# A change to a kernel

A Trainium2 kernel in raw Bass. Each change is traced through the code before it is run; then its result is given, and at the end why.

## The inputs

The reference program's inputs, by name, type and shape:

~~~text
x: float32 [1, 64, 512]
ctx_4096: float32 [1, 6272, 512]
mask_BxSxS2_ff0: float32 [1, 64, 6272]
L0_xattn_wq: float32 [512, 4096]
L0_xattn_wk: float32 [512, 1024]
L0_xattn_wv: float32 [512, 1024]
L0_xattn_wo: float32 [4096, 512]
L0_attn_w1: float32 [512, 512]
L0_attn_w2: float32 [512, 512]
L0_attn_b2: float32 [512]
L0_attn_sparse_mask: float32 [512, 512]
L0_ffn_W_res: float32 [16, 512]
L0_ffn_W_pre: float32 [4, 512]
L0_ffn_W_post: float32 [4, 512]
L0_ffn_H_res_base: float32 [4, 4]
L0_ffn_H_pre_base: float32 [4]
L0_ffn_H_post_base: float32 [4]
L0_ffn_gate: float32 [1]
L0_ffn_W_branch: float32 [128, 128]
~~~

## The kernel

This version passes the check below. Parts that the changes do not touch are left out, as marked.

~~~python
from contextlib import ExitStack
import concourse.bass as bass
from concourse import mybir
F32 = mybir.dt.float32
F32R = mybir.dt.float32r
ALU = mybir.AluOpType
ACT = mybir.ActivationFunctionType
AX_X = mybir.AxisListType.X
P = 128
D = 512
DC = D // P
TOK = 64
KEYS = 6272
HQ, HKV, DH = 32, 8, 128
HALF = DH // 2
KT = 7
BK = KT * P
NB = KEYS // BK
HB = BK // 2
UNITS = HKV // 2
QC = HQ // HKV * TOK
PIECES = 4
SCALE = float(DH) ** -0.5
EPS = 1e-5
RMS_EPS = 1.1920929e-07
# ... lines 26 to 34 stand in the diff
SC = 2 * DH
STAGED = [p for k in range(HKV) for p in (("wv" if k % 2 else "wk", k // 2), ("wq", 2 * k), ("wq", 2 * k + 1))]
def place_of(n):
    return n if n < 6 else 6 + (n - 6) % 3
# ... lines 39 to 44 left out
def perceiver(nc, A):
    with ExitStack() as ctx:
        def sb(name, shape, dt=F32):
            return ctx.enter_context(nc.sbuf_tensor(name, shape, dt))
        def ps(name, shape):
            return ctx.enter_context(nc.psum_tensor(name, shape, F32))
        def sem(name):
            return ctx.enter_context(nc.semaphore(name))
        base = -(-nc.sbuf_base // 32) * 32
        at = [base]
# ... lines 55 to 58 left out
        def place(name, shape, dt, where):
            return nc.alloc_sbuf_tensor_at(name, shape, dt, offset=where)
        R_WK_HI, R_WK_LO, R_WV_HI, R_WV_LO = (region(4 * DC * HKV * DH) for _ in range(4))
        R_CT_HI, R_CT_LO = (region(4 * DC * BK) for _ in range(2))
        R_V = region(4 * 2 * KT * 2 * DH)
        R_S = region(4 * 4 * BK)
        R_PT = region(4 * 2 * 2 * 2 * QC)
        R_ACC = region(4 * HKV * QC)
        R_RAW = region(4 * KT * DC * P)
# ... lines 68 to 80 left out
        acc = place("acc", [P, HKV, QC], F32, R_ACC)
        ctx_raw = place("ctx_raw", [P, KT, DC, P], F32, R_RAW)
        STAGE_AT = [R_V, R_V + 4096, R_V + 8192, R_PT, R_PT + 4096, R_S + 4 * 2 * BK, R_RAW, R_RAW + 4096, R_RAW + 8192]
        stage = [place(f"stage{i}", [P, DC, SC], F32, a) for i, a in enumerate(STAGE_AT)]
        w1_sb = place("w1_sb", [P, DC, D], F32, R_WK_HI)
# ... lines 86 to 94 stand in the diff
        qt_hi = sb("qt_hi", [P, HQ * TOK], F32R)
        qt_lo = sb("qt_lo", [P, HQ * TOK], F32R)
        mask_sb = sb("mask_sb", [P, BK])
# ... lines 98 to 103 left out
        ident = sb("ident", [P, P])
        x_sb = sb("x_sb", [TOK, D])
        xn = sb("xn", [TOK, D])
        xnT = sb("xnT", [P, DC, TOK])
        qtab = sb("qtab", [P, 2, TOK])
        bnst = sb("bnst", [TOK, 6])
        mv = sb("mv", [TOK, 4])
# ... lines 111 to 117 left out
        l_inv = sb("l_inv", [P, 16])
        b2_sb = sb("b2_sb", [TOK, D])
        wf_sb = sb("wf_sb", [P, DC, 24])
# ... lines 121 to 144 stand in the diff
        x2 = place("x2", [TOK, D], F32, R_S + 2048)
        xf = place("xf", [TOK, D], F32, R_S + 4096)
        t0 = place("t0", [TOK, D], F32, R_S + 6144)
        ob = place("ob", [TOK, D], F32, R_S + 8192)
# ... lines 149 to 154 stand in the diff
        p_o = ps("p_o", [P, 512])
        p_f = ps("p_f", [P, 512])
        x_loaded = sem("x_loaded")
        ident_loaded = sem("ident_loaded")
        qtab_loaded = sem("qtab_loaded")
        tail_loaded = sem("tail_loaded")
        stage_loaded = [sem(f"stage_loaded{i}") for i in range(len(STAGE_AT))]
        ctx_loaded = [sem(f"ctx_loaded{t}") for t in range(KT)]
# ... lines 163 to 166 left out
        wo_loaded = [sem(f"wo_loaded{i}") for i in range(4)]
        w_hi_ready = sem("w_hi_ready")
        w_lo_ready = sem("w_lo_ready")
        ctx_hi_ready = sem("ctx_hi_ready")
        ctx_lo_ready = sem("ctx_lo_ready")
# ... lines 172 to 185 left out
        scores_masked = sem("scores_masked")
# ... lines 187 to 196 left out
        factor_spread = sem("factor_spread")
        acc_scaled = sem("acc_scaled")
        acc_added = sem("acc_added")
        acc_cleared = sem("acc_cleared")
        const_ready = sem("const_ready")
        dve_step = sem("dve_step")
        act_step = sem("act_step")
        pool_step = sem("pool_step")
        pe_step = sem("pe_step")
        out_stored = sem("out_stored")
        sk_shifted = sem("sk_shifted")
        sk_exp = sem("sk_exp")
        sk_summed = sem("sk_summed")
# ... lines 210 to 218 stand in the diff
        DVE_X1 = DVE_LINV + 1
        DVE_VAR2, DVE_XN2, DVE_XNT2 = DVE_X1 + 3, DVE_X1 + 4, DVE_X1 + 5
# ... lines 221 to 237 stand in the diff
            def load_stage(n):
                kind, i = STAGED[n]
                k, r = divmod(n, 3)
                if 6 <= n < 9:
                    sp.wait_ge(ctx_hi_ready, KT)
                    sp.wait_ge(ctx_lo_ready, KT)
                elif n >= 9 and r == 0:
                    sp.wait_ge(w_hi_ready, k)
                    sp.wait_ge(w_lo_ready, k)
                elif n >= 9:
                    sp.wait_ge(q_projected, 2 * (k - 1) + r)
# ... lines 249 to 251 left out
            def load_rope(b):
                need(sp, k_products, 16 * b)
                sp.dma_start(cos_sb[:, :], A["cosT"][:, bass.ds(b * BK, BK)]).then_inc(rope_loaded, 16)
                sp.dma_start(sin_sb[:, :], A["sinT"][:, bass.ds(b * BK, BK)]).then_inc(rope_loaded, 16)
# ... lines 256 to 266 left out
            sp.dma_start(x_sb[:, :], A["x"]).then_inc(x_loaded, 16)
# ... lines 268 to 270 left out
            sp.dma_start(ident[:, :], A["ident"]).then_inc(ident_loaded, 16)
# ... lines 272 to 276 left out
            sp.dma_start(qtab[:, :, :], A["qrope"]).then_inc(qtab_loaded, 16)
            load_stage(1)
            load_stage(2)
            load_stage(3)
# ... lines 281 to 287 stand in the diff
            load_ctx(1, 6)
            sp.wait_ge(w_hi_ready, HKV)
            sp.wait_ge(w_lo_ready, HKV)
            for t in range(2):
                load_ctx(1, t)
            sp.wait_ge(q_projected, 2 * HKV)
            for t in range(2, 6):
                load_ctx(1, t)
            load_mask(1)
            with sp.Fori(2, NB) as b:
                load_rope(b)
# ... lines 299 to 313 stand in the diff
        def split_matmul(out, w_hi, w_lo, x_hi, x_lo, start, stop):
            nc.tensor.matmul(out, w_hi, x_hi, start=start, stop=False)
            nc.tensor.matmul(out, w_hi, x_lo, start=False, stop=False)
            return nc.tensor.matmul(out, w_lo, x_hi, start=False, stop=stop)
        def pe_project_k(pe, b, g, i):
            u = UNITS * b + g
            head, half = 2 * g + i // 2, i % 2
# ... lines 321 to 324 left out
            if i < 2 and g == 0:
                tiles = KT * b + (i + 1) * KT // 2 + 1 - i
                pe.wait_ge(ctx_hi_ready, tiles)
                pe.wait_ge(ctx_lo_ready, tiles)
# ... lines 329 to 375 left out
        def pe_spread(pe, h, s, g, src):
            for i in range(2):
                col = 2 * (2 * g + s) + i
                last = nc.tensor.transpose(p_f[:, i * P:(i + 1) * P], src[:, col:col + 1].to_broadcast([P, P]), ident[:, :])
            last.then_inc(factor_spread, 1)
# ... lines 381 to 389 left out
        def pe_pv(pe, h, s, p, v_count):
            pe.wait_ge(pt_lo_ready, 4 * h + p + 1)
            if p == 0:
                need(pe, acc_added, h)
            pe.wait_ge(v_lo_ready, v_count + p + 1)
            for j, t in enumerate(piece_tiles(p)):
                w = slice(s * DH, (s + 1) * DH)
                last = split_matmul(p_o[:, 0:QC], v_hi[:, t, w], v_lo[:, t, w], pt_hi[:, p % 2, j, :], pt_lo[:, p % 2, j, :],
                                    t == 0, t == KT - 1)
            last.then_inc(pv_done, 1)
        def pe_slot(pe, b, g, s, prev=True, last=False):
# ... lines 401 to 403 left out
            v_count = 4 * u if s else 4 * (u - 1)
# ... lines 405 to 440 left out
        def pe_mix(pe, i):
# ... lines 442 to 445 left out
            else:
                pe.wait_ge(dve_step, DVE_MIX + i - 1)
# ... lines 448 to 450 left out
            last.then_inc(pe_step, 1)
        @block.tensor
        def _(pe):
            pe.wait_ge(dve_step, DVE_XN)
# ... lines 455 to 457 left out
            last.then_inc(pe_step, 1)
            for i in range(2):
                pe_project_k(pe, 0, 0, i)
            pe.wait_ge(dve_step, DVE_XNT)
# ... lines 462 to 464 left out
            def pe_block(b, first=False, last=False):
                for g in range(UNITS):
                    for s in range(2):
                        pe_slot(pe, b, g, s, prev=not (first and g == 0 and s == 0), last=last)
            pe_block(0, first=True)
# ... lines 470 to 500 stand in the diff
                last.then_inc(pe_step, 1)
            pe.wait_ge(dve_step, DVE_XN2)
            transpose_rows(xn)
            pe.wait_ge(dve_step, DVE_XNT2)
# ... lines 505 to 523 stand in the diff
            need(act, pv_done, 4 * (2 * u - 1) + i + 1)
            n = len(piece_tiles(i)) * 2 * DH
            nc.scalar.activation(v_hi[:, 2 * i:2 * i + len(piece_tiles(i)), :].rearrange("p t n -> p (t n)"),
                                 p_kv[i % 2][:, 0:n], ACT.Copy).then_inc(v_hi_ready, 1)
        def act_k_hi(act, b, g, i):
# ... lines 529 to 531 left out
            nc.scalar.activation(kt_hi[:, i // 2, f * HB:(f + 1) * HB], rc[:, i % 2, 0:HB], ACT.Copy).then_inc(k_hi_ready, 1)
        def act_pt_hi(act, h, p):
# ... lines 534 to 536 left out
            nc.scalar.activation(pt_hi[:, p % 2, :, :].rearrange("p t n -> p (t n)")[:, 0:n], p_t[p % 2][:, 0:n],
                                 ACT.Copy).then_inc(pt_hi_ready, 1)
        def act_exp(act, b, g, s, i):
            n = 2 * (2 * (UNITS * b + g) + s) + i
            col = 2 * (2 * g + s) + i
            act.wait_ge(max_dropped, n + 1)
            nc.scalar.activation(fac[:, col:col + 1], m_drop[:, col:col + 1], ACT.Exp).then_inc(factor_ready, 1)
            act.wait_ge(max_negated, n + 1)
            nc.scalar.activation(scores[:, 2 * s + i, :], scores[:, 2 * s + i, :], ACT.Exp, bias=m_neg[:, col:col + 1],
                                 accum_out=rsum[:, col:col + 1]).then_inc(probs_ready, 1)
        @block.scalar
        def _(act):
            def w_hi(k):
                n = 3 * k
                act.wait_ge(stage_loaded[place_of(n)], 16 * turn_of(n))
                dst = (wv_hi if k % 2 else wk_hi)[:, :, k // 2 * SC:(k // 2 + 1) * SC]
# ... lines 553 to 620 left out
                act_block(b)
            act_block(NB - 1, last=True)
            for p in range(PIECES):
# ... lines 624 to 635 stand in the diff
                with act.Fori(0, SINK) as it:
                    for r in range(2):
                        act.wait_ge(sk_shifted, 2 * it + r + 1)
                        nc.scalar.activation(ee[:, :], tt[:, :], ACT.Exp).then_inc(sk_exp, 1)
                        act.wait_ge(sk_summed, 2 * it + r + 1)
                        nc.scalar.activation(lns[:, :], sm4[:, :], ACT.Ln).then_inc(sk_ln, 1)
                act.wait_ge(sk_shifted, 2 * SINK + 1)
                nc.scalar.activation(hres[:, :], tt[:, :], ACT.Exp).then_inc(sk_exp, 1)
        @block.gpsimd
        def _(pool):
            def w_lo(k):
                n = 3 * k
                cols = slice(k // 2 * SC, (k // 2 + 1) * SC)
                hi, lo = (wv_hi, wv_lo) if k % 2 else (wk_hi, wk_lo)
                pool.wait_ge(stage_loaded[place_of(n)], 16 * turn_of(n))
                pool.wait_ge(w_hi_ready, k + 1)
                nc.gpsimd.tensor_tensor(lo[:, :, cols], stage[place_of(n)][:, :, :], hi[:, :, cols].bitcast(F32),
                                        ALU.subtract).then_inc(w_lo_ready, 1)
            def rotate_q(k):
                pool.wait_ge(q_products, k + 1)
                nc.gpsimd.tensor_tensor(rq[:, :], rq[:, :], rqs[:, :], ALU.add).then_inc(q_rotated, 1)
# ... lines 657 to 674 left out
            nc.gpsimd.tensor_tensor(mv[:, 2:3], mv[:, 1:2], mv[:, 3:4], ALU.pow).then_inc(pool_step, 1)
# ... lines 676 to 695 left out
                for g in range(UNITS):
                    for i in range(4):
                        rotate(b + 1 if g == UNITS - 1 else b, (g + 1) % UNITS, i)
# ... lines 699 to 714 stand in the diff
                step(nc.vector.bn_aggr(mv[:, 0:2], bnst[:, :]))
                step(nc.vector.tensor_scalar(mv[:, 1:2], mv[:, 1:2], EPS, None, ALU.add), var_at)
            def normalise(dst, src, pool_at, at):
                dve.wait_ge(pool_step, pool_at)
                step(nc.vector.tensor_scalar(dst[:, :], src[:, :], mv[:, 0:1], mv[:, 2:3], ALU.subtract, ALU.mult), at)
            def ctx_lo(b, t):
                dve.wait_ge(ctx_hi_ready, KT * b + t + 1)
                dve.wait_ge(ctx_loaded[t], 16 * (b + 1))
                k = slice(t * P, (t + 1) * P)
                nc.vector.tensor_tensor(ct_lo[:, :, k], ctx_raw[:, t, :, :], ct_hi[:, :, k].bitcast(F32), ALU.subtract
                                        ).then_inc(ctx_lo_ready, 1)
            def q_rope(k):
# ... lines 727 to 732 left out
                for dst, frm, tab in ((rq, slice(0, P), 0), (rqs, slice(0, HALF), 1), (rqs, slice(HALF, P), 1)):
                    src = frm if tab == 0 else slice(HALF - frm.start, P + HALF - frm.stop)
# ... lines 735 to 738 left out
            def k_rope(b, g, i):
# ... lines 740 to 745 left out
                src = p_kv[i % 2]
# ... lines 747 to 758 left out
            def pt_low(h, p):
                dve.wait_ge(pt_hi_ready, 4 * h + p + 1)
                n = len(piece_tiles(p)) * QC
                nc.vector.tensor_tensor(pt_lo[:, p % 2, :, :].rearrange("p t n -> p (t n)")[:, 0:n], p_t[p % 2][:, 0:n],
                                        pt_hi[:, p % 2, :, :].bitcast(F32).rearrange("p t n -> p (t n)")[:, 0:n],
                                        ALU.subtract).then_inc(pt_lo_ready, 1)
            def mask_scores(b, g, s, i):
                h = 2 * (UNITS * b + g) + s
                n = 2 * h + i
                col = 2 * (2 * g + s) + i
# ... lines 769 to 776 left out
                nc.vector.tensor_tensor_reduce(out=scores[:, 2 * s + i, :].rearrange("p (f n) -> p f n", f=2),
                                               in0=p_s[:, :, 0:HB], in1=mask_sb[:, :].rearrange("p (f n) -> p f n", f=2),
                                               scale=1.0, scalar=m_run[:, c], op0=ALU.add, op1=ALU.max,
                                               accum_out=m_run[:, c]).then_inc(scores_masked, 1)
                dve.wait_ge(scores_masked, n + 1)
                dve.wait_ge(max_kept, n + 1)
                nc.vector.tensor_tensor(m_drop[:, c], m_old[:, c], m_run[:, c], ALU.subtract).then_inc(max_dropped, 1)
                nc.vector.tensor_scalar(m_neg[:, c], m_run[:, c], -1.0, None, ALU.mult).then_inc(max_negated, 1)
            def keep_sums(h, g, s):
# ... lines 786 to 789 left out
                nc.vector.tensor_tensor(l_run[:, c], l_run[:, c], fac[:, c], ALU.mult).then_inc(sums_kept, 1)
                dve.wait_ge(sums_kept, 2 * h + 1)
                nc.vector.tensor_tensor(l_run[:, c], l_run[:, c], rsum[:, c], ALU.add).then_inc(sums_kept, 1)
            def acc_scale(h, head):
                dve.wait_ge(factor_spread, h + 1)
                need(dve, acc_added, h)
                nc.vector.tensor_tensor(acc[:, head, :], acc[:, head, :], p_f[:, 0:QC], ALU.mult).then_inc(acc_scaled, 1)
            def acc_add(h, head):
                dve.wait_ge(pv_done, 4 * h + 4)
                dve.wait_ge(acc_scaled, h + 1)
# ... lines 800 to 806 stand in the diff
            step(nc.vector.tensor_copy(xnT[:, :, :].rearrange("p c n -> p (c n)"), p_o[:, 0:DC * TOK]), DVE_XNT)
            for t in range(4, KT):
                ctx_lo(0, t)
# ... lines 810 to 815 left out
            nc.vector.memset(acc[:, :, :].rearrange("p h n -> p (h n)"), 0.0).then_inc(acc_cleared, 1)
# ... lines 817 to 863 left out
            def dve_block(b, first=False, last=False):
                for g in range(UNITS):
                    for s in range(2):
                        dve_slot(b, g, s, prev=not (first and g == 0 and s == 0), last=last)
            dve_block(0, first=True)
            with dve.Fori(1, NB - 1) as b:
# ... lines 870 to 980 stand in the diff
                        nc.vector.tensor_reduce(mx4[:, :], t_in, AX_X, ALU.max).then_inc(sk_state, 1)
                        dve.wait_ge(sk_state, done + 2)
                        nc.vector.tensor_tensor(t_in, t_in, outer(mx4), ALU.subtract).then_inc(sk_shifted, 1)
                        dve.wait_ge(sk_exp, 2 * it + r + 1)
                        nc.vector.tensor_reduce(sm4[:, :], e_in, AX_X, ALU.add).then_inc(sk_summed, 1)
                        dve.wait_ge(sk_ln, 2 * it + r + 1)
# ... lines 987 to 1010 stand in the diff
    inv = (np.float32(1.0) / np.power(np.float32(10000.0), np.arange(0, DH, 2, dtype=np.float32) / np.float32(DH))).astype(np.float32)
    ang = (np.arange(KEYS, dtype=np.float32)[:, None] * inv[None, :]).astype(np.float64)
    return np.cos(ang).astype(np.float32), np.sin(ang).astype(np.float32)
def kernel(x, ctx_4096, mask_BxSxS2_ff0, L0_xattn_wq, L0_xattn_wk, L0_xattn_wv, L0_xattn_wo, L0_attn_w1, L0_attn_w2,
# ... lines 1015 to 1020 left out
    rows = lambda a, n: np.broadcast_to(np.asarray(a).reshape(1, -1), (n, np.asarray(a).size))
    arrays = {
        "x": np.asarray(x)[0],
        "ctxT": np.asarray(ctx_4096)[0].T,
        "mask": np.asarray(mask_BxSxS2_ff0)[0],
        "wq": L0_xattn_wq, "wk": L0_xattn_wk, "wv": L0_xattn_wv, "wo": L0_xattn_wo,
        "w1": L0_attn_w1, "w2t": np.asarray(L0_attn_w2).T, "b2": rows(L0_attn_b2, TOK), "smask": L0_attn_sparse_mask,
        "wffn": np.concatenate([np.asarray(L0_ffn_W_res), np.asarray(L0_ffn_W_pre), np.asarray(L0_ffn_W_post)]).T,
# ... lines 1029 to 1035 stand in the diff
    }
    arrays = {k: np.ascontiguousarray(v) for k, v in arrays.items()}
    nc = bacc.Bacc("TRN2", target_bir_lowering=False, num_devices=1, dynamic_dma_scratch_size=4096)
    A = {k: nc.dram_tensor(f"in_{k}", v.shape, mybir.dt.from_np(v.dtype), kind="ExternalInput").ap()
         for k, v in arrays.items()}
    A["out"] = nc.dram_tensor("out_x", (TOK, D), F32, kind="ExternalOutput").ap()
# ... lines 1042 to 1044 left out
~~~

## The check

Each version is built for the chip and then run in the instruction-level simulator with its race detector on. The run must end, and the outputs must be finite and agree with the reference within bounds. A version can fail by a data race, a semaphore race, a deadlock, NaN or inf, wrong values, a read of memory that it has not written, or a refusal by the build. The simulator fills memory that was never written with NaN and refuses most reads of bytes that still belong to an earlier tile.

## Change 1, to the kernel above

~~~diff
--- before.py
+++ after.py
@@ -26,9 +26,9 @@
 NS = 4
 SINK = 50
 INV_TAU = 10.0
-SINK_UNROLL = 5
-Z_SPREAD_MAX = 150.0
-SUM_MAX = 1e25
+SINK_UNROLL = 7
+assert (SINK - 1) % SINK_UNROLL == 0
+SPREAD_MAX = 64.0
 assert NB * BK == KEYS and UNITS == 4
 def piece_tiles(p):
     return range(2 * p, min(2 * p + 2, KT))
@@ -86,9 +86,9 @@
         w2t_sb = place("w2t_sb", [P, DC, D], F32, R_WK_HI + 4 * DC * D)
         smask_sb = place("smask_sb", [P, DC, D], F32, R_WK_LO)
         mixw = place("mixw", [P, DC, D], F32, R_WK_LO + 4 * DC * D)
-        wo_sb = [place("wo0", [P, 8, D], F32, R_WV_HI), place("wo1", [P, 8, D], F32, R_WV_LO),
-                 place("wo2", [P, 14, D], F32, R_CT_HI), place("wo3", [P, 2, D], F32, R_RAW)]
-        WO_FIRST = [0, 8, 16, 30, 32]
+        wo_sb = [place("wo0", [P, 7, D], F32, R_RAW), place("wo1", [P, 8, D], F32, R_WV_HI),
+                 place("wo2", [P, 8, D], F32, R_WV_LO), place("wo3", [P, 9, D], F32, R_CT_HI)]
+        WO_FIRST = [0, 7, 15, 23, 32]
         assert R_CT_LO == R_CT_HI + 4 * 7 * D
         kt_hi = sb("kt_hi", [P, 2, BK], F32R)
         kt_lo = sb("kt_lo", [P, 2, BK], F32R)
@@ -121,24 +121,25 @@
         hb_sb = sb("hb_sb", [TOK, 24])
         gate_sb = sb("gate_sb", [TOK, 1])
         wb_sb = sb("wb_sb", [P, P])
-        eye_sb = sb("eye_sb", [TOK, 16])
-        half_sb = sb("half_sb", [TOK, 1])
         lg = sb("lg", [TOK, 24])
         zz = sb("zz", [TOK, 16])
         tt = sb("tt", [TOK, 16])
         ee = sb("ee", [TOK, 16])
         uu = sb("uu", [TOK, 4])
         vv = sb("vv", [TOK, 4])
+        mx6 = sb("mx6", [TOK, 6])
         mx4 = sb("mx4", [TOK, 4])
         sm4 = sb("sm4", [TOK, 4])
         lns = sb("lns", [TOK, 4])
+        sh = sb("sh", [TOK, 24])
+        hp = sb("hp", [TOK, 8])
         hres = sb("hres", [TOK, 16])
-        hp = sb("hp", [TOK, 16])
+        hsum = sb("hsum", [TOK, 4])
         kk = sb("kk", [TOK, 16])
-        zlim = sb("zlim", [TOK, 8])
-        sums = sb("sums", [TOK, 2 * SINK_UNROLL, NS])
-        sums_max = sb("sums_max", [TOK, 2 * SINK_UNROLL, NS])
-        sums_min = sb("sums_min", [TOK, 2 * SINK_UNROLL, NS])
+        hg = sb("hg", [TOK, 16])
+        gg = sb("gg", [TOK, 4])
+        zlim = sb("zlim", [TOK, 4])
+        sums = sb("sums", [TOK, NS])
         wide = sb("wide", [1, 2])
         wide_flag = sb("wide_flag", [1, 1], mybir.dt.int32)
         x1 = place("x1", [TOK, D], F32, R_S)
@@ -149,6 +150,7 @@
         xpre = place("xpre", [TOK, P], F32, R_S + 10240)
         ybr = place("ybr", [TOK, P], F32, R_S + 10752)
         xpT = place("xpT", [P, TOK], F32, R_S + 11264)
+        t1 = place("t1", [TOK, D], F32, R_S + 11520)
         p_s = ps("p_s", [P, 2, 512])
         p_t = [ps(f"p_t{i}", [P, 512]) for i in range(2)]
         p_kv = [ps(f"p_kv{i}", [P, 512]) for i in range(2)]
@@ -210,9 +212,10 @@
         sk_ln = sem("sk_ln")
         sk_state = sem("sk_state")
         sk_linear = sem("sk_linear")
-        sk_limits = sem("sk_limits")
+        inv_spread = sem("inv_spread")
+        acc_normal = sem("acc_normal")
         PE_XNT, PE_MIX = 1, 5
-        PE_Y, PE_X1T, PE_Z, PE_XNT3, PE_LOGITS, PE_XPT, PE_BR, PE_WIDE = 6, 7, 8, 9, 10, 11, 12, 13
+        PE_Y, PE_X1T, PE_Z, PE_XNT3, PE_LOGITS, PE_WIDE, PE_XPT, PE_BR = 6, 7, 8, 9, 10, 11, 12, 13
         DVE_VAR, DVE_XN, DVE_XNT = 3, 4, 5
         DVE_MIX = 7
         DVE_LINV = DVE_MIX + 4 + 1
@@ -221,17 +224,17 @@
         DVE_Z = DVE_XNT2 + 1
         DVE_X2 = DVE_Z + 1
         DVE_VAR3, DVE_XF = DVE_X2 + 3, DVE_X2 + 4
-        DVE_MS, DVE_XRMS, DVE_XNT3 = DVE_XF + 2, DVE_XF + 3, DVE_XF + 4
-        DVE_LG = DVE_XNT3 + 1
-        DVE_PMAX = DVE_LG + 2
-        DVE_ZS = DVE_PMAX + 6
-        DVE_PRE = DVE_ZS + 3
-        DVE_XPRE = DVE_PRE + 4
-        DVE_XPT = DVE_XPRE + 1
-        DVE_YBR = DVE_XPT + 1
-        DVE_BOUND = DVE_YBR + 9
-        DVE_FLAG = DVE_BOUND + 2
-        DVE_END = DVE_FLAG + 4 + 5 * NS
+        DVE_SQ, DVE_XNT3, DVE_MS = DVE_XF + 1, DVE_XF + 2, DVE_XF + 3
+        DVE_GATE = DVE_MS + 3
+        DVE_LG = DVE_GATE + 1
+        DVE_SHIFT = DVE_LG + 2
+        DVE_SPREAD = DVE_SHIFT + 3
+        DVE_HP = DVE_SPREAD + 3
+        DVE_FLAG = DVE_HP + 2
+        DVE_HG = DVE_FLAG + 1
+        DVE_END = DVE_HG + 3 * NS
+        ACT_GELU, ACT_GATE, ACT_K, ACT_HP, ACT_XPT, ACT_YBR = 1, 2, 3, 4, 5, 6
+        POOL_RSTD1, POOL_RSTD2, POOL_RSTD3, POOL_RRMS, POOL_XPRE, POOL_BASE, POOL_END = 2, 3, 4, 5, 8, 12, 16
         block = ctx.enter_context(nc.Block())
         @block.sync
         def _(sp):
@@ -281,7 +284,7 @@
             load_mask(0)
             for n in range(4, len(STAGED)):
                 load_stage(n)
-            for dst, src in ((b2_sb, "b2"), (hb_sb, "hbase"), (gate_sb, "gate"), (wb_sb, "wbranch"), (eye_sb, "eye")):
+            for dst, src in ((b2_sb, "b2"), (hb_sb, "hbase"), (gate_sb, "gate"), (wb_sb, "wbranch")):
                 sp.dma_start(dst[:, :], A[src]).then_inc(tail_loaded, 16)
             sp.dma_start(wf_sb[:, :, :], A["wffn"].rearrange("(c p) n -> p c n", p=P)).then_inc(tail_loaded, 16)
             load_rope(1)
@@ -299,15 +302,21 @@
                 for t in range(KT):
                     load_ctx(b, t)
                 load_mask(b)
+            def load_wo(i):
+                a, z = WO_FIRST[i], WO_FIRST[i + 1]
+                sp.dma_start(wo_sb[i][:, :, :], A["wo"][a * P:z * P, :].rearrange("(h p) n -> p h n", p=P)
+                             ).then_inc(wo_loaded[i], 16)
+            sp.wait_ge(ctx_hi_ready, KT * NB)
+            sp.wait_ge(ctx_lo_ready, KT * NB)
+            load_wo(0)
             sp.wait_ge(k_projected, 16 * NB)
             sp.dma_start(w1_sb[:, :, :], A["w1"].rearrange("(c p) n -> p c n", p=P)).then_inc(w12_loaded, 16)
             sp.dma_start(w2t_sb[:, :, :], A["w2t"].rearrange("(c p) n -> p c n", p=P)).then_inc(w12_loaded, 16)
             sp.dma_start(smask_sb[:, :, :], A["smask"].rearrange("(c p) n -> p c n", p=P)).then_inc(smask_loaded, 16)
             sp.wait_ge(v_projected, 16 * NB)
-            for i in range(4):
-                a, z = WO_FIRST[i], WO_FIRST[i + 1]
-                sp.dma_start(wo_sb[i][:, :, :], A["wo"][a * P:z * P, :].rearrange("(h p) n -> p h n", p=P)
-                             ).then_inc(wo_loaded[i], 16)
+            for i in range(1, 4):
+                load_wo(i)
+            sp.wait_ge(pool_step, POOL_END)
             sp.wait_ge(dve_step, DVE_END)
             sp.dma_start(A["out"], ob[:, :]).then_inc(out_stored, 16)
             sp.wait_ge(out_stored, 16)
@@ -470,31 +479,50 @@
             with pe.Fori(1, NB - 1) as b:
                 pe_block(b)
             pe_block(NB - 1, last=True)
+            def inv_spread_pair(k):
+                if k < 2:
+                    pe.wait_ge(dve_step, DVE_LINV)
+                    pe.wait_ge(scores_masked, 16 * NB)
+                else:
+                    pe.wait_ge(acc_normal, k - 1)
+                for i in range(4):
+                    col = 4 * k + i
+                    last = nc.tensor.transpose(p_s[:, k % 2, i * P:(i + 1) * P],
+                                               l_inv[:, col:col + 1].to_broadcast([P, P]), ident[:, :])
+                last.then_inc(inv_spread, 1)
+            def project_out(first, end):
+                for hq in range(first, end):
+                    i = max(j for j in range(4) if WO_FIRST[j] <= hq)
+                    if hq == 0:
+                        pe.wait_ge(dve_step, DVE_MIX + 3)
+                    if hq == WO_FIRST[i]:
+                        pe.wait_ge(wo_loaded[i], 16)
+                    if hq % 8 == 0:
+                        pe.wait_ge(acc_normal, hq // 8 + 1)
+                    last = nc.tensor.matmul(p_kv[0][0:TOK, :], acc[:, hq // 4, (hq % 4) * TOK:(hq % 4 + 1) * TOK],
+                                            wo_sb[i][:, hq - WO_FIRST[i], :], start=(hq == 0), stop=(hq == HQ - 1))
+                return last
             h = 8 * NB - 1
+            v_count = 16 * NB - 4
             pe_transpose_probs(pe, h, 1, 0)
             pe.wait_ge(factor_ready, 2 * h + 2)
             pe.wait_ge(acc_scaled, h)
             pe_spread(pe, h, 1, UNITS - 1, fac)
             pe_transpose_probs(pe, h, 1, 1)
-            pe_pv(pe, h, 1, 0, 16 * NB - 4)
+            inv_spread_pair(0)
+            inv_spread_pair(1)
+            pe_pv(pe, h, 1, 0, v_count)
             pe_transpose_probs(pe, h, 1, 2)
-            pe_pv(pe, h, 1, 1, 16 * NB - 4)
+            project_out(0, 2)
+            pe_pv(pe, h, 1, 1, v_count)
             pe_transpose_probs(pe, h, 1, 3)
-            pe_pv(pe, h, 1, 2, 16 * NB - 4)
-            pe_pv(pe, h, 1, 3, 16 * NB - 4)
-            pe.wait_ge(dve_step, DVE_LINV)
-            for g in range(HKV):
-                pe.wait_ge(acc_scaled, 8 * NB + g)
-                pe_spread(pe, None, g % 2, g // 2, l_inv)
-            for hq in range(HQ):
-                i = max(j for j in range(4) if WO_FIRST[j] <= hq)
-                if hq == WO_FIRST[i]:
-                    pe.wait_ge(wo_loaded[i], 16)
-                if hq % 4 == 0:
-                    pe.wait_ge(acc_scaled, 8 * NB + hq // 4 + 1)
-                last = nc.tensor.matmul(p_o[0:TOK, :], acc[:, hq // 4, (hq % 4) * TOK:(hq % 4 + 1) * TOK],
-                                        wo_sb[i][:, hq - WO_FIRST[i], :], start=(hq == 0), stop=(hq == HQ - 1))
-            last.then_inc(pe_step, 1)
+            project_out(2, 4)
+            pe_pv(pe, h, 1, 2, v_count)
+            pe_pv(pe, h, 1, 3, v_count)
+            inv_spread_pair(2)
+            project_out(4, 8)
+            inv_spread_pair(3)
+            project_out(8, HQ).then_inc(pe_step, 1)
             def transpose_rows(src):
                 for c in range(DC):
                     last = nc.tensor.transpose(p_f[:, c * TOK:(c + 1) * TOK], src[:, c * P:(c + 1) * P], ident[0:TOK, 0:TOK])
@@ -505,19 +533,19 @@
             for c in range(DC):
                 last = nc.tensor.matmul(p_o[0:TOK, :], xnT[:, c, :], mixw[:, c, :], start=(c == 0), stop=(c == DC - 1))
             last.then_inc(pe_step, 1)
-            pe.wait_ge(dve_step, DVE_XRMS)
-            transpose_rows(xn)
+            pe.wait_ge(dve_step, DVE_XF)
+            transpose_rows(xf)
             pe.wait_ge(dve_step, DVE_XNT3)
-            pe.wait_ge(tail_loaded, 96)
+            pe.wait_ge(tail_loaded, 80)
             for c in range(DC):
                 last = nc.tensor.matmul(p_o[0:TOK, 0:24], xnT[:, c, :], wf_sb[:, c, :], start=(c == 0), stop=(c == DC - 1))
             last.then_inc(pe_step, 1)
-            pe.wait_ge(dve_step, DVE_XPRE)
+            pe.wait_ge(dve_step, DVE_SPREAD)
+            nc.tensor.transpose(p_t[0][0:1, 0:TOK], zlim[:, 2:3], ident[0:TOK, 0:TOK]).then_inc(pe_step, 1)
+            pe.wait_ge(pool_step, POOL_XPRE)
             nc.tensor.transpose(p_f[:, 0:TOK], xpre[:, :], ident[0:TOK, 0:TOK]).then_inc(pe_step, 1)
-            pe.wait_ge(dve_step, DVE_XPT)
-            nc.tensor.matmul(p_o[0:TOK, 0:P], xpT[:, :], wb_sb[:, :], start=True, stop=True).then_inc(pe_step, 1)
-            pe.wait_ge(dve_step, DVE_BOUND)
-            nc.tensor.transpose(p_f[0:1, 0:TOK], zlim[:, 2:3], ident[0:TOK, 0:TOK]).then_inc(pe_step, 1)
+            pe.wait_ge(act_step, ACT_XPT)
+            nc.tensor.matmul(p_t[1][0:TOK, 0:P], xpT[:, :], wb_sb[:, :], start=True, stop=True).then_inc(pe_step, 1)
         def act_v_hi(act, b, g, i):
             u = UNITS * b + g
             act.wait_ge(v_projected, 4 * u + i + 1)
@@ -624,12 +652,15 @@
                 act_pt_hi(act, 8 * NB - 1, p)
             act.wait_ge(dve_step, DVE_Z)
             nc.scalar.activation(x2[:, :], t0[:, :], ACT.Gelu).then_inc(act_step, 1)
-            act.wait_ge(tail_loaded, 96)
-            nc.scalar.activation(half_sb[:, :], gate_sb[:, :], ACT.Exp, scale=-1.0).then_inc(act_step, 1)
-            act.wait_ge(dve_step, DVE_PMAX)
-            nc.scalar.activation(hp[:, 0:8], hp[:, 8:16], ACT.Exp).then_inc(act_step, 1)
-            act.wait_ge(dve_step, DVE_ZS)
-            nc.scalar.activation(kk[:, :], tt[:, :], ACT.Exp).then_inc(act_step, 1)
+            act.wait_ge(tail_loaded, 80)
+            nc.scalar.activation(gg[:, 0:1], gate_sb[:, :], ACT.Exp, scale=-1.0).then_inc(act_step, 1)
+            act.wait_ge(dve_step, DVE_SHIFT)
+            nc.scalar.activation(kk[:, :], sh[:, 0:16], ACT.Exp, scale=INV_TAU).then_inc(act_step, 1)
+            nc.scalar.activation(hp[:, :], sh[:, 16:24], ACT.Exp).then_inc(act_step, 1)
+            act.wait_ge(pe_step, PE_XPT)
+            nc.scalar.activation(xpT[:, :], p_f[:, 0:TOK], ACT.Copy).then_inc(act_step, 1)
+            act.wait_ge(pe_step, PE_BR)
+            nc.scalar.activation(ybr[:, :], p_t[1][0:TOK, 0:P], ACT.Copy).then_inc(act_step, 1)
             act.wait_ge(dve_step, DVE_FLAG)
             again = act.value_load(wide_flag[0:1, 0:1])
             with act.If(again == 1):
@@ -699,16 +730,47 @@
             for g in range(UNITS - 1):
                 for i in range(4):
                     rotate(NB - 1, g + 1, i)
-            for k in range(3):
-                pool.wait_ge(dve_step, (DVE_VAR2, DVE_VAR3, DVE_MS)[k])
+            for at in (DVE_VAR2, DVE_VAR3, DVE_MS):
+                pool.wait_ge(dve_step, at)
                 nc.gpsimd.tensor_tensor(mv[:, 2:3], mv[:, 1:2], mv[:, 3:4], ALU.pow).then_inc(pool_step, 1)
+            steps = [POOL_RRMS]
+            def pool_op(out, a, b, op):
+                pool.wait_ge(pool_step, steps[0])
+                nc.gpsimd.tensor_tensor(out, a, b, op).then_inc(pool_step, 1)
+                steps[0] += 1
+            def streams(x):
+                return x[:, :].rearrange("p (n c) -> p n c", n=NS)
+            def each(x):
+                return x.unsqueeze(2).to_broadcast([TOK, NS, P])
+            def stream_sum(x, out, plus=None):
+                pool_op(x[:, 0:2 * P], x[:, 0:2 * P], x[:, 2 * P:4 * P], ALU.add)
+                if plus is not None:
+                    pool_op(x[:, 0:P], x[:, 0:P], x[:, P:2 * P], ALU.add)
+                    pool_op(out, x[:, 0:P], plus, ALU.add)
+                else:
+                    pool_op(out, x[:, 0:P], x[:, P:2 * P], ALU.add)
+            pool.wait_ge(dve_step, DVE_HP)
+            pool_op(streams(t1), streams(xf), each(hp[:, 0:NS]), ALU.mult)
+            stream_sum(t1, xpre[:, :])
+            assert steps[0] == POOL_XPRE
+            pool_op(t0[:, :], xf[:, :], gg[:, 3:4].to_broadcast([TOK, D]), ALU.mult)
+            pool_op(t0[:, :], t0[:, :], x2[:, :], ALU.add)
+            pool.wait_ge(act_step, ACT_YBR)
+            pool_op(streams(t1), ybr[:, :].unsqueeze(1).to_broadcast([TOK, NS, P]), each(hp[:, NS:2 * NS]), ALU.mult)
+            pool_op(ob[:, :], t0[:, :], t1[:, :], ALU.add)
+            assert steps[0] == POOL_BASE
+            pool.wait_ge(dve_step, DVE_HG)
+            pool_op(streams(t1), streams(xf), each(hg[:, 3 * NS:4 * NS]), ALU.mult)
+            stream_sum(t1, ob[:, 3 * P:4 * P], plus=ob[:, 3 * P:4 * P])
+            assert steps[0] == POOL_END
         @block.vector
         def _(dve):
             count = [0]
-            def step(ins, expect=None):
+            def step(ins, expect=None, wait=True):
                 count[0] += 1
                 ins.then_inc(dve_step, 1)
-                dve.wait_ge(dve_step, count[0])
+                if wait:
+                    dve.wait_ge(dve_step, count[0])
                 assert expect is None or expect == count[0], (expect, count[0])
             def layer_stats(src, var_at):
                 step(nc.vector.bn_stats(bnst[:, :], src[:, :]))
@@ -800,7 +862,7 @@
                 nc.vector.tensor_tensor(acc[:, head, :], acc[:, head, :], p_o[:, 0:QC], ALU.add).then_inc(acc_added, 1)
             dve.wait_ge(x_loaded, 16)
             layer_stats(x_sb, DVE_VAR)
-            normalise(xn, x_sb, 2, DVE_XN)
+            normalise(xn, x_sb, POOL_RSTD1, DVE_XN)
             for t in range(4):
                 ctx_lo(0, t)
             dve.wait_ge(pe_step, PE_XNT)
@@ -870,111 +932,117 @@
                 dve_block(b)
             dve_block(NB - 1, last=True)
             h = 8 * NB - 1
-            acc_scale(h, HKV - 1)
-            for p in range(PIECES):
-                pt_low(h, p)
-            acc_add(h, HKV - 1)
             dve.wait_ge(sums_kept, 2 * h + 2)
             step(nc.vector.reciprocal(l_inv[:, :], l_run[:, :]), DVE_LINV)
-            dve.wait_ge(acc_added, 8 * NB)
-            for head in range(HKV):
-                dve.wait_ge(factor_spread, 8 * NB + head + 1)
-                nc.vector.tensor_tensor(acc[:, head, :], acc[:, head, :], p_f[:, 0:QC], ALU.mult).then_inc(acc_scaled, 1)
+            def acc_normalise(k):
+                dve.wait_ge(inv_spread, k + 1)
+                dve.wait_ge(acc_added, min(8 * (NB - 1) + 2 * k + 2, 8 * NB))
+                nc.vector.tensor_tensor(acc[:, 2 * k:2 * k + 2, :], acc[:, 2 * k:2 * k + 2, :],
+                                        p_s[:, k % 2, :].rearrange("p (h n) -> p h n", h=2), ALU.mult).then_inc(acc_normal, 1)
+            pt_low(h, 0)
+            acc_scale(h, HKV - 1)
+            pt_low(h, 1)
+            acc_normalise(0)
+            acc_normalise(1)
+            pt_low(h, 2)
+            pt_low(h, 3)
+            acc_normalise(2)
+            acc_add(h, HKV - 1)
+            acc_normalise(3)
             dve.wait_ge(pe_step, PE_Y)
-            step(nc.vector.tensor_tensor(x1[:, :], p_o[0:TOK, :], x_sb[:, :], ALU.add), DVE_X1)
+            step(nc.vector.tensor_tensor(x1[:, :], p_kv[0][0:TOK, :], x_sb[:, :], ALU.add), DVE_X1)
             layer_stats(x1, DVE_VAR2)
-            normalise(xn, x1, 3, DVE_XN2)
+            normalise(xn, x1, POOL_RSTD2, DVE_XN2)
             dve.wait_ge(pe_step, PE_X1T)
             step(nc.vector.tensor_copy(xnT[:, :, :].rearrange("p c n -> p (c n)"), p_f[:, 0:DC * TOK]), DVE_XNT2)
             dve.wait_ge(pe_step, PE_Z)
-            dve.wait_ge(tail_loaded, 96)
+            dve.wait_ge(tail_loaded, 80)
             step(nc.vector.tensor_tensor(t0[:, :], p_o[0:TOK, :], b2_sb[:, :], ALU.add), DVE_Z)
-            dve.wait_ge(act_step, 1)
+            dve.wait_ge(act_step, ACT_GELU)
             step(nc.vector.tensor_tensor(x2[:, :], x2[:, :], x1[:, :], ALU.add), DVE_X2)
             layer_stats(x2, DVE_VAR3)
-            normalise(xf, x2, 4, DVE_XF)
+            normalise(xf, x2, POOL_RSTD3, DVE_XF)
             step(nc.vector.tensor_tensor_reduce(out=t0[:, :], in0=xf[:, :], in1=xf[:, :], scale=1.0, scalar=0.0,
-                                                op0=ALU.mult, op1=ALU.add, accum_out=mv[:, 0:1]))
+                                                op0=ALU.mult, op1=ALU.add, accum_out=mv[:, 0:1]), DVE_SQ, wait=False)
+            dve.wait_ge(pe_step, PE_XNT3)
+            step(nc.vector.tensor_copy(xnT[:, :, :].rearrange("p c n -> p (c n)"), p_f[:, 0:DC * TOK]), DVE_XNT3,
+                 wait=False)
+            dve.wait_ge(dve_step, DVE_SQ)
             step(nc.vector.tensor_scalar(mv[:, 1:2], mv[:, 0:1], 1.0 / D, RMS_EPS, ALU.mult, ALU.add), DVE_MS)
-            dve.wait_ge(pool_step, 5)
-            step(nc.vector.tensor_scalar(xn[:, :], xf[:, :], mv[:, 2:3], None, ALU.mult), DVE_XRMS)
-            dve.wait_ge(pe_step, PE_XNT3)
-            step(nc.vector.tensor_copy(xnT[:, :, :].rearrange("p c n -> p (c n)"), p_f[:, 0:DC * TOK]), DVE_XNT3)
+            dve.wait_ge(act_step, ACT_GATE)
+            step(nc.vector.tensor_scalar(gg[:, 1:2], gg[:, 0:1], 1.0, None, ALU.add))
+            step(nc.vector.reciprocal(gg[:, 2:3], gg[:, 1:2]))
+            step(nc.vector.tensor_tensor(gg[:, 3:4], gg[:, 0:1], gg[:, 2:3], ALU.mult), DVE_GATE)
             dve.wait_ge(pe_step, PE_LOGITS)
-            step(nc.vector.tensor_tensor(lg[:, :], p_o[0:TOK, 0:24], hb_sb[:, :], ALU.add), DVE_LG)
-            step(nc.vector.tensor_reduce(mx4[:, 0:2], lg[:, 16:24].rearrange("p (k n) -> p k n", k=2), AX_X, ALU.max))
-            step(nc.vector.tensor_tensor(hp[:, 8:16].rearrange("p (k n) -> p k n", k=2),
-                                         lg[:, 16:24].rearrange("p (k n) -> p k n", k=2),
-                                         mx4[:, 0:2].unsqueeze(2).to_broadcast([TOK, 2, 4]), ALU.subtract), DVE_PMAX)
-            step(nc.vector.tensor_scalar(zz[:, :], lg[:, 0:16], INV_TAU, None, ALU.mult))
-            step(nc.vector.tensor_reduce(zlim[:, 0:1], zz[:, :], AX_X, ALU.max))
-            step(nc.vector.tensor_reduce(zlim[:, 1:2], zz[:, :], AX_X, ALU.min))
-            step(nc.vector.tensor_tensor(zlim[:, 2:3], zlim[:, 0:1], zlim[:, 1:2], ALU.subtract))
-            step(nc.vector.scalar_tensor_tensor(out=zlim[:, 3:4], in0=zlim[:, 2:3], scalar=0.5, in1=zlim[:, 1:2],
-                                                op0=ALU.mult, op1=ALU.add))
-            step(nc.vector.tensor_scalar(tt[:, :], zz[:, :], zlim[:, 3:4], None, ALU.subtract), DVE_ZS)
-            dve.wait_ge(act_step, 3)
-            step(nc.vector.tensor_reduce(sm4[:, 0:2], hp[:, 0:8].rearrange("p (k n) -> p k n", k=2), AX_X, ALU.add))
-            step(nc.vector.reciprocal(sm4[:, 2:4], sm4[:, 0:2]))
-            step(nc.vector.tensor_tensor(hp[:, 0:8].rearrange("p (k n) -> p k n", k=2),
-                                         hp[:, 0:8].rearrange("p (k n) -> p k n", k=2),
-                                         sm4[:, 2:4].unsqueeze(2).to_broadcast([TOK, 2, 4]), ALU.mult), DVE_PRE)
-            step(nc.vector.tensor_scalar(xpre[:, :], xf[:, 0:P], hp[:, 0:1], None, ALU.mult))
-            for n in range(1, NS):
-                step(nc.vector.scalar_tensor_tensor(out=xpre[:, :], in0=xf[:, n * P:(n + 1) * P], scalar=hp[:, n:n + 1],
-                                                    in1=xpre[:, :], op0=ALU.mult, op1=ALU.add))
-            dve.wait_ge(pe_step, PE_XPT)
-            step(nc.vector.tensor_copy(xpT[:, :], p_f[:, 0:TOK]), DVE_XPT)
+            dve.wait_ge(pool_step, POOL_RRMS)
+            step(nc.vector.scalar_tensor_tensor(out=lg[:, :], in0=p_o[0:TOK, 0:24], scalar=mv[:, 2:3], in1=hb_sb[:, :],
+                                                op0=ALU.mult, op1=ALU.add), DVE_LG)
+            def fours(x):
+                return x.rearrange("p (k n) -> p k n", n=4)
+            step(nc.vector.tensor_reduce(mx6[:, :], fours(lg[:, :]), AX_X, ALU.max))
+            step(nc.vector.tensor_tensor(fours(sh[:, :]), fours(lg[:, :]), mx6[:, :].unsqueeze(2).to_broadcast([TOK, 6, 4]),
+                                         ALU.subtract), DVE_SHIFT, wait=False)
+            step(nc.vector.tensor_reduce(zlim[:, 0:1], lg[:, 0:16], AX_X, ALU.max), wait=False)
+            step(nc.vector.tensor_reduce(zlim[:, 1:2], lg[:, 0:16], AX_X, ALU.min))
+            step(nc.vector.tensor_tensor(zlim[:, 2:3], zlim[:, 0:1], zlim[:, 1:2], ALU.subtract), DVE_SPREAD, wait=False)
             def rows_of(x, order):
                 return x[:, :].rearrange(f"p (i j) -> p {order}", j=NS)
             def inner(x):
                 return x[:, :].unsqueeze(1).to_broadcast([TOK, NS, NS])
             def outer(x):
                 return x[:, :].unsqueeze(2).to_broadcast([TOK, NS, NS])
-            t_in = rows_of(tt, "i j")
-            e_in = rows_of(ee, "i j")
             HALVES = (("i j", vv, uu), ("j i", uu, vv))
-            dve.wait_ge(pe_step, PE_BR)
-            step(nc.vector.tensor_copy(ybr[:, :], p_o[0:TOK, 0:P]), DVE_YBR)
-            step(nc.vector.memset(vv[:, :], 1.0))
-            step(nc.vector.memset(sums_max[:, :, :], 1.0))
-            step(nc.vector.memset(sums_min[:, :, :], 1.0))
-            dve.wait_ge(act_step, 4)
-            with dve.Fori(0, SINK // SINK_UNROLL) as it:
-                for k in range(2 * SINK_UNROLL):
-                    order, other, mine = HALVES[k % 2]
-                    done = 3 * (2 * SINK_UNROLL * it + k)
-                    dve.wait_ge(sk_linear, done)
-                    nc.vector.tensor_tensor(t_in, rows_of(kk, order), inner(other), ALU.mult).then_inc(sk_linear, 1)
-                    dve.wait_ge(sk_linear, done + 1)
-                    nc.vector.tensor_reduce(sums[:, k, :], t_in, AX_X, ALU.add).then_inc(sk_linear, 1)
-                    dve.wait_ge(sk_linear, done + 2)
-                    nc.vector.reciprocal(mine[:, :], sums[:, k, :]).then_inc(sk_linear, 1)
-                dve.wait_ge(sk_limits, 2 * it)
-                nc.vector.tensor_tensor(sums_max[:, :, :], sums_max[:, :, :], sums[:, :, :], ALU.max).then_inc(sk_limits, 1)
-                nc.vector.tensor_tensor(sums_min[:, :, :], sums_min[:, :, :], sums[:, :, :], ALU.min).then_inc(sk_limits, 1)
+            def sink_weigh(r):
+                nc.vector.tensor_tensor(rows_of(tt, "i j"), rows_of(kk, HALVES[r][0]), inner(HALVES[r][1]), ALU.mult
+                                        ).then_inc(sk_linear, 1)
+            def sink_sum(src):
+                nc.vector.tensor_reduce(sums[:, :], rows_of(src, "i j"), AX_X, ALU.add).then_inc(sk_linear, 1)
+            def sink_invert(r):
+                nc.vector.reciprocal(HALVES[r][2][:, :], sums[:, :]).then_inc(sk_linear, 1)
+            dve.wait_ge(act_step, ACT_K)
+            sink_sum(kk)
+            dve.wait_ge(act_step, ACT_HP)
+            step(nc.vector.tensor_reduce(hsum[:, 0:2], fours(hp[:, :]), AX_X, ALU.add), wait=False)
+            dve.wait_ge(sk_linear, 1)
+            sink_invert(0)
+            dve.wait_ge(dve_step, DVE_HP - 2)
+            step(nc.vector.reciprocal(hsum[:, 2:4], hsum[:, 0:2]), wait=False)
+            dve.wait_ge(sk_linear, 2)
+            sink_weigh(1)
+            dve.wait_ge(dve_step, DVE_HP - 1)
+            step(nc.vector.tensor_tensor(fours(hp[:, :]), fours(hp[:, :]), hsum[:, 2:4].unsqueeze(2).to_broadcast([TOK, 2, 4]),
+                                         ALU.mult), DVE_HP, wait=False)
+            dve.wait_ge(sk_linear, 3)
+            sink_sum(tt)
+            dve.wait_ge(sk_linear, 4)
+            sink_invert(1)
+            dve.wait_ge(pe_step, PE_WIDE)
+            step(nc.vector.tensor_reduce(wide[:, 0:1], p_t[0][0:1, 0:TOK], AX_X, ALU.max))
+            step(nc.vector.tensor_scalar(wide_flag[:, :], wide[:, 0:1], SPREAD_MAX / INV_TAU, None, ALU.is_gt), DVE_FLAG)
+            again = dve.value_load(wide_flag[0:1, 0:1])
+            with dve.Fori(0, (SINK - 1) // SINK_UNROLL) as turn:
+                for k in range(SINK_UNROLL):
+                    for r in range(2):
+                        done = 6 * (SINK_UNROLL * turn + k) + 3 * r + 5
+                        dve.wait_ge(sk_linear, done)
+                        sink_weigh(r)
+                        dve.wait_ge(sk_linear, done + 1)
+                        sink_sum(tt)
+                        dve.wait_ge(sk_linear, done + 2)
+                        sink_invert(r)
+            dve.wait_ge(sk_linear, 6 * SINK - 1)
+            nc.vector.tensor_tensor(rows_of(tt, "i j"), rows_of(kk, "i j"), inner(vv), ALU.mult).then_inc(sk_linear, 1)
             dve.wait_ge(sk_linear, 6 * SINK)
-            dve.wait_ge(sk_limits, 2 * SINK // SINK_UNROLL)
-            step(nc.vector.tensor_reduce(zlim[:, 4:5], sums_max[:, :, :].rearrange("p k n -> p (k n)"), AX_X, ALU.max))
-            step(nc.vector.tensor_reduce(zlim[:, 5:6], sums_min[:, :, :].rearrange("p k n -> p (k n)"), AX_X, ALU.min))
-            step(nc.vector.reciprocal(zlim[:, 6:7], zlim[:, 5:6]))
-            step(nc.vector.tensor_tensor(zlim[:, 7:8], zlim[:, 4:5], zlim[:, 6:7], ALU.max))
-            step(nc.vector.tensor_scalar(zlim[:, 3:4], zlim[:, 2:3], 1.0 / Z_SPREAD_MAX, None, ALU.mult))
-            step(nc.vector.scalar_tensor_tensor(out=zlim[:, 2:3], in0=zlim[:, 7:8], scalar=1.0 / SUM_MAX,
-                                                in1=zlim[:, 3:4], op0=ALU.mult, op1=ALU.max), DVE_BOUND)
-            nc.vector.tensor_tensor(t_in, rows_of(kk, "i j"), inner(vv), ALU.mult).then_inc(sk_linear, 1)
+            nc.vector.tensor_tensor(rows_of(hres, "i j"), rows_of(tt, "i j"), outer(uu), ALU.mult).then_inc(sk_linear, 1)
             dve.wait_ge(sk_linear, 6 * SINK + 1)
-            nc.vector.tensor_tensor(rows_of(hres, "i j"), t_in, outer(uu), ALU.mult).then_inc(sk_linear, 1)
-            dve.wait_ge(sk_linear, 6 * SINK + 2)
-            dve.wait_ge(pe_step, PE_WIDE)
-            step(nc.vector.tensor_reduce(wide[:, 0:1], p_f[0:1, 0:TOK], AX_X, ALU.max))
-            step(nc.vector.tensor_scalar(wide_flag[:, :], wide[:, 0:1], 1.0, None, ALU.is_gt), DVE_FLAG)
-            again = dve.value_load(wide_flag[0:1, 0:1])
             with dve.If(again == 1):
+                t_in = rows_of(tt, "i j")
+                e_in = rows_of(ee, "i j")
                 nc.vector.memset(vv[:, :], 0.0).then_inc(sk_state, 1)
+                nc.vector.tensor_scalar(zz[:, :], lg[:, 0:16], INV_TAU, None, ALU.mult).then_inc(sk_state, 1)
                 with dve.Fori(0, SINK) as it:
                     for r, (order, other, mine) in enumerate(HALVES):
-                        done = 8 * it + 4 * r + 1
+                        done = 8 * it + 4 * r + 2
                         dve.wait_ge(sk_state, done)
                         nc.vector.tensor_tensor(t_in, rows_of(zz, order), inner(other), ALU.add).then_inc(sk_state, 1)
                         dve.wait_ge(sk_state, done + 1)
@@ -987,24 +1055,21 @@
                         nc.vector.tensor_tensor(mine[:, :], lns[:, :], mx4[:, :], ALU.add).then_inc(sk_state, 1)
                         dve.wait_ge(sk_state, done + 3)
                         nc.vector.tensor_scalar(mine[:, :], mine[:, :], -1.0, None, ALU.mult).then_inc(sk_state, 1)
-                dve.wait_ge(sk_state, 8 * SINK + 1)
+                dve.wait_ge(sk_state, 8 * SINK + 2)
                 nc.vector.tensor_tensor(t_in, rows_of(zz, "i j"), inner(vv), ALU.add).then_inc(sk_state, 1)
-                dve.wait_ge(sk_state, 8 * SINK + 2)
+                dve.wait_ge(sk_state, 8 * SINK + 3)
                 nc.vector.tensor_tensor(t_in, t_in, outer(uu), ALU.add).then_inc(sk_shifted, 1)
                 dve.wait_ge(sk_exp, 2 * SINK + 1)
-            step(nc.vector.tensor_scalar(half_sb[:, :], half_sb[:, :], 1.0, None, ALU.add))
-            step(nc.vector.reciprocal(gate_sb[:, :], half_sb[:, :]))
-            step(nc.vector.tensor_tensor(hres[:, :], hres[:, :], eye_sb[:, :], ALU.subtract))
-            step(nc.vector.scalar_tensor_tensor(out=hres[:, :], in0=hres[:, :], scalar=gate_sb[:, :], in1=eye_sb[:, :],
-                                                op0=ALU.mult, op1=ALU.add))
-            for i in range(NS):
-                o = ob[:, i * P:(i + 1) * P]
-                step(nc.vector.scalar_tensor_tensor(out=o, in0=ybr[:, :], scalar=hp[:, 4 + i:5 + i],
-                                                    in1=x2[:, i * P:(i + 1) * P], op0=ALU.mult, op1=ALU.add))
-                for j in range(NS):
+            step(nc.vector.tensor_scalar(hg[:, :], hres[:, :], gg[:, 2:3], None, ALU.mult), DVE_HG)
+            dve.wait_ge(pool_step, POOL_BASE)
+            for j in range(NS):
+                for i in range(NS - 1):
+                    o = ob[:, i * P:(i + 1) * P]
+                    if j:
+                        dve.wait_ge(dve_step, count[0] - 2)
                     step(nc.vector.scalar_tensor_tensor(out=o, in0=xf[:, j * P:(j + 1) * P],
-                                                        scalar=hres[:, NS * i + j:NS * i + j + 1],
-                                                        in1=o, op0=ALU.mult, op1=ALU.add))
+                                                        scalar=hg[:, NS * i + j:NS * i + j + 1],
+                                                        in1=o, op0=ALU.mult, op1=ALU.add), wait=False)
             assert count[0] == DVE_END, (count[0], DVE_END)
 def rope_tables():
     import numpy as np
@@ -1029,7 +1094,7 @@
         "hbase": rows(np.concatenate([np.asarray(L0_ffn_H_res_base).ravel(), np.asarray(L0_ffn_H_pre_base),
                                       np.asarray(L0_ffn_H_post_base)]), TOK),
         "gate": rows(L0_ffn_gate, TOK), "wbranch": L0_ffn_W_branch,
-        "ident": np.eye(P, dtype=np.float32), "eye": rows(np.eye(NS, dtype=np.float32), TOK),
+        "ident": np.eye(P, dtype=np.float32),
         "cosT": np.concatenate([cos.T, cos.T]), "sinT": np.concatenate([sin.T, -sin.T]),
         "qrope": np.stack([np.concatenate([cos.T, cos.T])[:, :TOK], np.concatenate([sin.T, -sin.T])[:, :TOK]],
                           axis=1) * np.float32(SCALE),
~~~

### Trace

1. Hunks in order.
- Constants: SINK_UNROLL 7, SPREAD_MAX 64.
- `wo_sb` is re-split 7/8/8/9 over R_RAW, R_WV_HI, R_WV_LO and R_CT_HI.
- Small tiles: eye, half and sums_max/min go. mx6, sh, hsum, hg, gg come; hp and zlim shrink. `t1` is at R_S+11520.
- Semaphores `inv_spread` and `acc_normal` are added, `sk_limits` removed. Step constants are renumbered.
- SP: no eye load, early `load_wo(0)`, a POOL_END wait.
- PE: the inverse spread moves to p_s, the projection to p_kv[0], interleaved with the last PV. Tail transposes use p_t.
- ACT: gate, kk, hp, xpT, ybr.
- Pool: stream sums.
- DVE: last head, statistics, Sinkhorn loop, output loop.

2. `wo` space. wo0 takes 7·512·4 = 14336 bytes, and R_RAW is 4·7·4·128 = 14336. wo1 and wo2 take 16384 each, the size of R_WV_HI and R_WV_LO. wo3 takes 18432 from R_CT_HI, spilling 4096 into R_CT_LO, whose adjacency is asserted. Could wo0 overwrite live ctx_raw? SP first waits `ctx_hi_ready, KT * NB` and `ctx_lo_ready, KT * NB` (49 each), so the last raw tile has been read. wo1 to wo3 stay behind `v_projected, 16 * NB`, and SP has waited for `k_projected, 16 * NB` as well.

3. R_S is 14336 bytes. xpT ends at 11264+256 = 11520; t1 runs 11520 to 13568. Nothing overlaps. New small tiles total less than the removed ones.

4. p_s reuse. For k<2 PE waits DVE_LINV (12) and `scores_masked, 16 * NB`, which is every mask read. k=2 writes bank 0 after `acc_normal` 1; k=3 writes bank 1 after 2. Columns 4k..4k+3 cover heads 2k and 2k+1, 256 each, matching `"p (h n) -> p h n", h=2`. DVE reading one p_s bank meets PE only in the other; the Trainium skill's PSUM page treats separate banks as free of collision.

5. p_kv[0] as projection output: is an older reader still there? The mix code is left out, but inv_spread_pair(0) has already waited dve_step 12, beyond DVE_MIX+3 = 10. For V, PE's pv of slot h-1, called from the last slot, uses v_count 4u with u = 4·NB−1, reaching `v_lo_ready` 16·NB by p=3, so the V pieces have been consumed. The group opened with `start=(hq == 0)` is interleaved only with p_o, p_t and p_s writes. The skill's PSUM page says a starting matmul clears bits only in its own bank, so the partial sum survives.

6. Deadlock in the last head, by queue.
- DVE: LINV, pt_low 0, acc_scale, pt_low 1, normalise 0 and 1, pt_low 2 and 3, normalise 2, acc_add, normalise 3.
- PE: transpose 0, spread, transpose 1, pairs 0 and 1, pv 0, transpose 2, project 0-1, pv 1, transpose 3, project 2-3, pv 2, pv 3, pair 2, project 4-7, pair 3, the rest.
Project 0 needs acc_normal 1, which needs pt_low 1 and pair 0; transpose 1, which pt_low 1 needs, and pair 0 are both earlier on PE. pv 1 needs pt_low 1. pv 3 needs pt_low 3, ahead of normalise 2. Normalise 2 needs pair 2, after pv 3. acc_add needs pv 3. hq=16 waits acc_normal 3; hq=24 waits 4, supplied by pair 3, issued before project 8. No cycle.

7. acc ordering. Normalise k waits `min(8 * (NB - 1) + 2 * k + 2, 8 * NB)`: k=0 gives 50 with NB=7, the last-block adds of heads 0 and 1; k=3 gives 56. hq 4 to 7 belong to KV head 1, covered by acc_normal 1; hq 8 waits for 2.

8. DVE counts. LINV 12, X1 13, VAR2 16, XN2 17, XNT2 18, Z 19, X2 20, VAR3 23, XF 24, SQ 25, XNT3 26, MS 27, GATE 30, LG 31, mx6 32, SHIFT 33, max 34, min 35, SPREAD 36, hsum 37, inverse 38, HP 39, wide 40, FLAG 41, HG 42, then 3·4 = 12 to END 54. All equal the constants.

9. Unwaited steps. SQ writes t0 and mv[:,0:1]; MS waits DVE_SQ. The max into zlim[:,0:1] is unwaited, but min waits 35, and 36 comes after. hsum is read after DVE_HP−2 = 37, its inverse after 38. The VectorE queue is strict FIFO by the skill's PSUM page; these waits supply the visibility that the skill says issue order alone does not.

10. Logits. `transpose_rows(xf)` follows DVE_XF; the row factor mv[:,2:3] multiplies after the matmul, and a per-row scalar commutes. One PSUM input only. tail_loaded is 4+1 DMAs, 80, and the printed waits say 80. PE steps run Y 6, X1T 7, Z 8, XNT3 9, LOGITS 10, WIDE 11, XPT 12, BR 13, as declared.

11. Sinkhorn. Row shifting kk only rescales u. Prologue: sum 1, invert 2, weigh 3, sum 4, invert 5. Turn 0, k=0, r=0 has done=5; r=1 has 8; k=1 has 11. Mid, turn 3, k=0: 6·21+5 = 131. Last, turn 6, k=6, r=1: 6·48+8 = 296, ending at 299 = 6·SINK−1. Final products make 300 and 301, both awaited. vv is first written by invert(1), before any read.

12. Fallback. memset and zz give sk_state 2; `done = 8 * it + 4 * r + 2` agrees; exit values 402 and 403 match. zz is scaled from lg inside the branch, before use. Could the linear path overflow? The flag limit is a logit spread of 6.4, exp(−64), far above fp32 underflow. Beyond that the fallback overwrites hres, though extreme spreads could leave an inf in discarded tiles; the inputs are not shown.

13. ACT, PE, Pool ring. ACT_K and ACT_HP need SHIFT; HP 39 needs ACT_HP; Pool XPRE needs HP; PE_XPT needs XPRE; ACT_XPT, then PE_BR, then ACT_YBR, then POOL_BASE. After HP, FLAG needs PE_WIDE alone from another engine, issued before the XPRE wait. The ring is open. p_f is rewritten after its XNT3 read.

14. Pool counts: product 6, sums 7 and 8 (XPRE), t0 9 and 10, t1 11, ob 12 (BASE), then 13 to 16 (END). Each op waits for the preceding pool_step, and all operands are in SBUF. gg3 (30) precedes HP (39).

15. Output. DVE accumulates streams 0 to 2, Pool stream 3 with hg[12:16]: disjoint columns of ob. At j>0 the wait count−2 names the op three places back, the same stream. gg2 is the sigmoid and gg3 is 1 − sigmoid, so g·H + (1−g)·I is preserved. SP waits POOL_END and DVE_END.

16. Forecast: no fault follows from the printed lines. The riskiest new access is the projection into p_kv[0] during the last PV; the DVE_LINV wait and v_lo_ready 16·NB close it. Residual doubt sits in left-out lines and input range. A pass is expected.

Verdict before the run: it passes the check (chance of passing: 87 in 100).

### Result

The version passed the check.

## Why change 1 passed

A near version produced NaN or inf:

~~~text
NonfiniteError: kk has 977 nonfinite elements, 95.41015625%
~~~

From that version to this one (the hunks that bear on the fault; 4 others are left out):

~~~diff
--- before.py
+++ after.py
@@ -29,6 +29,5 @@
 SINK_UNROLL = 7
 assert (SINK - 1) % SINK_UNROLL == 0
-SINK_ONE = 2.0 ** 58
-SPREAD_MAX = 62.0
+SPREAD_MAX = 64.0
 assert NB * BK == KEYS and UNITS == 4
 def piece_tiles(p):
@@ -992,25 +992,29 @@
             def outer(x):
                 return x[:, :].unsqueeze(2).to_broadcast([TOK, NS, NS])
-            ORDERS = ("i j", "j i")
-            def sink_sum(r):
-                nc.vector.tensor_reduce(sums[:, :], rows_of(kk, ORDERS[r]), AX_X, ALU.add).then_inc(sk_linear, 1)
-            def sink_divide(r):
-                nc.vector.scalar_tensor_tensor(out=rows_of(kk, ORDERS[r]), in0=rows_of(kk, ORDERS[r]), scalar=SINK_ONE,
-                                               in1=outer(sums), op0=ALU.mult, op1=ALU.mult).then_inc(sk_linear, 1)
+            HALVES = (("i j", vv, uu), ("j i", uu, vv))
+            def sink_weigh(r):
+                nc.vector.tensor_tensor(rows_of(tt, "i j"), rows_of(kk, HALVES[r][0]), inner(HALVES[r][1]), ALU.mult
+                                        ).then_inc(sk_linear, 1)
+            def sink_sum(src):
+                nc.vector.tensor_reduce(sums[:, :], rows_of(src, "i j"), AX_X, ALU.add).then_inc(sk_linear, 1)
+            def sink_invert(r):
+                nc.vector.reciprocal(HALVES[r][2][:, :], sums[:, :]).then_inc(sk_linear, 1)
             dve.wait_ge(act_step, ACT_K)
-            sink_sum(0)
+            sink_sum(kk)
             dve.wait_ge(act_step, ACT_HP)
             step(nc.vector.tensor_reduce(hsum[:, 0:2], fours(hp[:, :]), AX_X, ALU.add), wait=False)
             dve.wait_ge(sk_linear, 1)
-            sink_divide(0)
+            sink_invert(0)
             dve.wait_ge(dve_step, DVE_HP - 2)
             step(nc.vector.reciprocal(hsum[:, 2:4], hsum[:, 0:2]), wait=False)
             dve.wait_ge(sk_linear, 2)
-            sink_sum(1)
+            sink_weigh(1)
             dve.wait_ge(dve_step, DVE_HP - 1)
             step(nc.vector.tensor_tensor(fours(hp[:, :]), fours(hp[:, :]), hsum[:, 2:4].unsqueeze(2).to_broadcast([TOK, 2, 4]),
                                          ALU.mult), DVE_HP, wait=False)
             dve.wait_ge(sk_linear, 3)
-            sink_divide(1)
+            sink_sum(tt)
+            dve.wait_ge(sk_linear, 4)
+            sink_invert(1)
             dve.wait_ge(pe_step, PE_WIDE)
             step(nc.vector.tensor_reduce(wide[:, 0:1], p_t[0][0:1, 0:TOK], AX_X, ALU.max))
@@ -1020,10 +1024,16 @@
                 for k in range(SINK_UNROLL):
                     for r in range(2):
-                        done = 4 * (SINK_UNROLL * turn + k + 1) + 2 * r
+                        done = 6 * (SINK_UNROLL * turn + k) + 3 * r + 5
                         dve.wait_ge(sk_linear, done)
-                        sink_sum(r)
+                        sink_weigh(r)
                         dve.wait_ge(sk_linear, done + 1)
-                        sink_divide(r)
-            dve.wait_ge(sk_linear, 4 * SINK)
+                        sink_sum(tt)
+                        dve.wait_ge(sk_linear, done + 2)
+                        sink_invert(r)
+            dve.wait_ge(sk_linear, 6 * SINK - 1)
+            nc.vector.tensor_tensor(rows_of(tt, "i j"), rows_of(kk, "i j"), inner(vv), ALU.mult).then_inc(sk_linear, 1)
+            dve.wait_ge(sk_linear, 6 * SINK)
+            nc.vector.tensor_tensor(rows_of(hres, "i j"), rows_of(tt, "i j"), outer(uu), ALU.mult).then_inc(sk_linear, 1)
+            dve.wait_ge(sk_linear, 6 * SINK + 1)
             with dve.If(again == 1):
                 t_in = rows_of(tt, "i j")
~~~

The easiest place to break is the range of the linear Sinkhorn path. The near version rescaled `kk` in place. `sink_divide` multiplies `kk` by `SINK_ONE` and then again by `outer(sums)`, with `op1=ALU.mult`, and no reciprocal of `sums` stands between.

The row maximum of `kk` is 1 and its row sum lies between 1 and 4, so the first call leaves a row maximum of 2^58 or more. In the second call that element meets another 2^58 and a column sum of at least 2^58, giving at least 2^174. That is beyond fp32, whose limit is near 2^128. This arithmetic comes from the code. The message agrees: it names `kk`, and 977 of its 64·16 = 1024 elements is 95.41015625%. It does not name the instruction, so the second call is the likely first overflow.

The passing version never writes `kk` in this loop. `nc.vector.reciprocal(HALVES[r][2][:, :], sums[:, :])` puts true inverses into `uu` and `vv`. After each half step the product of `kk` with both vectors sums to one along that axis, and `hres` is formed once at the end. The wait counts fit: the last inversion brings `sk_linear` to 299, which is `6 * SINK - 1`.

On a chip. No chip run of this version is shown, and a pass in the simulator leaves that open.

The trace in hindsight. No step that the verdict rests on is false. Step 1's "Tail transposes use p_t" is too broad: only the transpose of `zlim` goes to `p_t[0]`, the other new use, `p_t[1]`, is a matmul, and the transpose of `xpre` still writes `p_f`, as step 13 assumes. Step 11 came nearest to the deciding point: its counts from 5 through 131 and 296 to 299 recount correctly, and it saw that row shifting only rescales `uu`. Step 12 asked about overflow but answered only for `kk`, by underflow; it never bounded the inverses. Step 16 named the projection into `p_kv[0]` as the riskiest access instead. Step 5's closing of that access rests on the pv call inside the last slot, whose lines are left out. Step 6 likewise relies on waits in left-out helpers. The pass settles the doubt over input range for the tested inputs only; spreads that leave an inf in discarded tiles are not run as far as the output shows.

To carry over. When an iterative normalisation is rewritten, follow the magnitude of its state through the first two half steps, and check that every sum is inverted before it is used as a factor.
